# Chained attention blocks with convolutional linear attention and feed-forward, two batches

A Trainium2 kernel in raw Bass, and a series of changes to it. Each change is traced through the code, then its result is given.

The kernel takes two images of 128 channels by 256 positions through several attention stages, a convolutional linear attention and a feed-forward layer. The tensor engine writes products and transposes into eight PSUM banks, and in the early stages batch b uses banks 4b to 4b+3. The scalar and vector engines evacuate those banks and do exponentials, maxima and sums, while the Pool engine takes inverse roots and some additions. Each of these four engines runs its own tuples of (stage, batch) pairs, and a loop of 16 head steps cycles through shared banks and rings of buffers. Named semaphores, raised by the instruction that finishes a buffer, are what orders one engine against another.

## The inputs

The reference program's inputs, by name, type and shape:

~~~text
x: float32 [2, 128, 16, 16]
L0_conv_gamma: float32 [128]
L0_conv_beta: float32 [128]
L0_conv_wq: float32 [128, 128]
L0_conv_bq: float32 [128]
L0_conv_wk: float32 [128, 128]
L0_conv_bk: float32 [128]
L0_conv_wv: float32 [128, 128]
L0_conv_bv: float32 [128]
L0_conv_wp: float32 [128, 128]
L0_conv_bp: float32 [128]
L1_conv_Wq: float32 [16, 128]
L1_conv_bq: float32 [16]
L1_conv_Wk: float32 [16, 128]
L1_conv_bk: float32 [16]
L1_conv_Wv: float32 [128, 128]
L1_conv_bv: float32 [128]
L1_conv_gamma_pam: float32 [1]
L1_conv_gamma_cam: float32 [1]
L2_conv_Wq: float32 [192, 128]
L2_conv_Wk: float32 [192, 128]
L2_conv_Wv: float32 [128, 128]
L2_conv_Wout: float32 [128, 128]
L2_conv_bout: float32 [128]
L3_conv_norm_g: float32 [128, 1, 1]
L3_conv_q_w: float32 [128, 128]
L3_conv_q_dw: float32 [128, 1, 3, 3]
L3_conv_k_w: float32 [128, 128]
L3_conv_k_dw: float32 [128, 1, 3, 3]
L3_conv_v_w: float32 [128, 128]
L3_conv_v_dw: float32 [128, 1, 3, 3]
L3_conv_out_w: float32 [128, 128]
L3_conv_out_norm_g: float32 [128, 1, 1]
L3_conv_ff_g1: float32 [128, 1, 1]
L3_conv_ff_w1: float32 [256, 128]
L3_conv_ff_g2: float32 [256, 1, 1]
L3_conv_ff_w2: float32 [128, 256]
~~~

## The kernel

This version passes the check below. Parts that the changes do not touch are left out, as marked.

~~~python
import concourse.bass as bass
from concourse import mybir
from contextlib import ExitStack
NB = 2
C = 128
H = W = 16
N = H * W
NT = N // 128
CQ = C // 8
HEADS, D = 8, 16
QUAD = 32
HG = C // QUAD
NG = HEADS // HG
EMB = 64
HID = 2 * C
TAPS = 9
PARTS = 3
PAIRS = C // D
GN_GROUP = 4
EPS_GN, EPS_LN = 1e-6, 1e-5
PACK_A = [("gmean", C),
          ("gamma", 1), ("beta", 1), ("bq0", 1), ("bk0", 1), ("bv0", 1), ("bp0", 1),
# ... lines 23 to 25 left out
FIRST_A = PACK_A[:-5]
PACK_B = [("wqkT1", 2 * QUAD), ("wvT1", C),
          ("wqx", C), ("wkx", C), ("wqe", C), ("wke", C), ("emb", N), ("headcol", HEADS),
          ("wv2", C), ("wout", C)]
PACK_C = [("w1x1T", 3 * C), ("cmean", C), ("headmask", C), ("outwT", C), ("w1T", HID), ("w2T", HID), ("kdw", TAPS), ("vdw", TAPS)]
def places(pack):
    at, out = 0, {}
    for name, width in pack:
        out[name] = (at, at + width)
        at += width
    return out, at
def build(nc, x, pack_a, pack_b, pack_c, taps, out):
    fp32 = mybir.dt.float32
    ALU = mybir.AluOpType
    ACT = mybir.ActivationFunctionType
    AX = mybir.AxisListType
    with ExitStack() as ctx:
        def sb(name, shape):
            return ctx.enter_context(nc.sbuf_tensor(name, shape, fp32))
        def sb16(name, shape):
            return ctx.enter_context(nc.sbuf_tensor(name, shape, mybir.dt.bfloat16))
        def sem(name):
            return ctx.enter_context(nc.semaphore(name))
# ... lines 49 to 52 left out
        def A(name):
            return wa[:, at_a[name][0]:at_a[name][1]]
        def B(name):
            return wb[:, at_b[name][0]:at_b[name][1]]
        def K(name):
            return wc[:, at_c[name][0]:at_c[name][1]]
# ... lines 59 to 74 left out
        def per_batch(name, shape):
            return [sb(f"{name}_{b}", shape) for b in range(NB)]
# ... lines 77 to 104 left out
        stacks_dram = [nc.dram_tensor(f"stacks_{n}", (HEADS, D, PAIRS, N), mybir.dt.bfloat16, kind="Internal").ap() for n in "qk"]
# ... lines 106 to 110 left out
        LAG = 3
# ... lines 112 to 134 left out
        bank = [ctx.enter_context(nc.psum_tensor(f"bank{i}", [128, 512], fp32)) for i in range(8)]
        def tiles(t, n=NT):
            return t[:, :].rearrange("p (t c) -> p t c", t=n)
        LA, LB, LC, LD = (bank[6], bank[4]), (bank[3], bank[7]), (bank[2], bank[0]), (bank[5], bank[1])
        STEPS = NB * HEADS
        def head_of(u):
            b, n = divmod(u, HEADS)
            g, i = divmod(n, HG)
            return b, NG * i + g
        CENTRE_FIRST = [(0, 0), (0, -1)] + [(dy, dx) for dy in (-1, 0, 1) for dx in (-1, 0, 1) if (dy, dx) not in ((0, 0), (0, -1))]
        def tap(name, dy, dx):
            return K(name)[:, 3 * (dy + 1) + dx + 1:3 * (dy + 1) + dx + 2]
        def shifted(dy, dx):
            return ((slice(max(0, -dy), H - max(0, dy)), slice(max(0, -dx), W - max(0, dx))),
                    (slice(max(0, dy), H + min(0, dy)), slice(max(0, dx), W + min(0, dx))))
        NAMES = """a2_in warm_set vec a_in x_in b_in c_in tap_in zeroed mhalf_set wg_done conv_w wpv_p wpv_w bias0_w gbv_w outw_c w1g_w w1c_w
            w2g_w w2m_p w2c_w gin0_d g0_p ve0_d rstd0_d hn0_d q0_p k0_p v0_p q0_d k0_d v0_d s0_p max0_d e0_d
            rs0_d t0_p pT0_d rb0_p rb0_d pv0_p x1_d qk1_p v1_p q1_d k1_d v1_d s1_p max1_d e1_d rs1_d t1_p
            pT1_d rb1_p rb1_d pv1_p pam_d pamT_p pamT_d cen_p min_d ce_d ceT_p ceT_d co_p x2_d q2_p k2_p v2_p
            q2_d k2_d v2_d s2_p e2_d t2_p pT2e_d pT2o_d pv2_p rs2_d qh2_d rsx2_d f0_d f2_d rb2_p rb2_d o2_d w2_p
            x3_d x3T_p ve3_d rs3_d mean3_p xc3_d rb3_p f_d k3m_d ek_d ekT_p ekT_d v3_d qs_d eq_d qn_d qT_p qT_d
            ctx_p cm_d o3_p th_d s3_d yc_p yT_p ycg_d ve4_d rs4_d rb4_p x4_d x4T_p ve5_d rs5_d h_p h_d ve6_d
            rs6_d rb6_p rb6_d hT_p hT_d ff_p y_d emb_p emb_d v2_zeroed table_set stored part_d rest_d parts_d spilled stacks0_in stacks1_in max2_d k1x1_p v1x1_p vprod_d vsum_d v3_p q3_p""".split()
        s = {n: sem(n) for n in NAMES}
        block = ctx.enter_context(nc.Block())
        @block.sync
        def _(sp):
            sp.dma_start(x0[0][:, :], x[0].rearrange("c h w -> c (h w)")).then_inc(s["x_in"], 16)
            first = at_a[FIRST_A[-1][0]][1]
            sp.dma_start(wa[:, 0:first], pack_a[:, 0:first]).then_inc(s["a_in"], 16)
            sp.dma_start(wa[:, first:width_a], pack_a[:, first:width_a]).then_inc(s["a2_in"], 16)
            sp.dma_start(wb[:, :], pack_b).then_inc(s["b_in"], 16)
            sp.dma_start(wc[:, :], pack_c).then_inc(s["c_in"], 16)
            for n in range(2):
                sp.wait_ge(s["parts_d"], n + 1)
                rows = stacks_dram[n].rearrange("h d j n -> (h d) j n")
                for j in range(0, PAIRS, PARTS):
                    width = min(PARTS, PAIRS - j)
                    src = parts2[n][:, 0:width, :] if n else parts2[n][:, j // PARTS:j // PARTS + 1, :].broadcast_to([128, width, N])
                    sp.dma_start(rows[:, j:j + width, :], src).then_inc(s["spilled"], 16)
            sp.wait_ge(s["spilled"], 16 * 2 * -(-PAIRS // PARTS))
# ... lines 176 to 183 left out
        def _(pool):
# ... lines 185 to 189 left out
            def inverse_root(dst, src, ready, done, b, width):
                pool.wait_ge(ready, b + 1)
                nc.gpsimd.tensor_tensor(dst, src, mhalf[:, 0:width], ALU.pow).then_inc(done, 1)
# ... lines 193 to 213 left out
            def root(n, ready, done):
                return lambda b: inverse_root(rs3[b][:, n, :], ve3[b][:, n, :], ready, done, b, NT)
            root3, root4 = root(0, s["ve3_d"], s["rs3_d"]), root(1, s["ve4_d"], s["rs4_d"])
            root5, root6 = root(2, s["ve5_d"], s["rs5_d"]), root(3, s["ve6_d"], s["rs6_d"])
            def v_sums(first, last):
                def stage(b):
                    for n in range(first, last):
                        (oy, ox), (iy, ix) = shifted(*CENTRE_FIRST[n])
                        pool.wait_ge(s["vprod_d"], TAPS * b + n + 1)
                        if n > 1:
                            pool.wait_ge(s["vsum_d"], (TAPS - 1) * b + n - 1)
                        nc.gpsimd.tensor_add(vacc[b][:, oy, ox], vacc[b][:, oy, ox], vprod[n - 1][:, iy, ix]).then_inc(s["vsum_d"], 1)
                return stage
            def rs2_widen(b):
                pool.wait_ge(s["rs2_d"], b + 1)
                nc.gpsimd.tensor_copy(rsx2[b][:, :, :, :], rsum2[b][:, :, :].unsqueeze(3).broadcast_to([128, NT, HEADS, D])).then_inc(s["rsx2_d"], 1)
            for stage, b in ((rs2_widen, 0), (root3, 0), (v_sums(1, 7), 0), (root3, 1), (v_sums(7, TAPS), 0), (v_sums(1, TAPS), 1),
                             (root4, 0), (root4, 1), (root5, 0), (root5, 1), (root6, 0), (root6, 1)):
                stage(b)
        @block.scalar
        def _(act):
            act.dma_start(x0[1][:, :], x[1].rearrange("c h w -> c (h w)")).then_inc(s["x_in"], 16)
            act.dma_start(tapw[:, :], taps.partition_broadcast(128)).then_inc(s["tap_in"], 16)
            def exps(b, src, dst, nm, sums, max_d, e_d):
                act.wait_ge(max_d, b + 1)
                for t in range(NT):
                    nc.scalar.activation(dst[b][:, t, :], tiles(src)[:, t, :], ACT.Exp, bias=nm[:, t:t + 1],
                                         accum_out=sums[:, t:t + 1]).then_inc(e_d, 1)
            def k0_evac(b):
                act.wait_ge(s["k0_p"], b + 1)
                nc.scalar.activation(k0[b][:, :], bank[4 * b + 1][:, 0:N], ACT.Identity, bias=A("bk0")).then_inc(s["k0_d"], 1)
            def v0_evac(b):
                act.wait_ge(s["v0_p"], b + 1)
                nc.scalar.activation(v0[b][:, :, :], tiles(bank[4 * b + 2], 4)[:, 0:NT, :], ACT.Copy).then_inc(s["v0_d"], 1)
            def exps0(b):
                exps(b, bank[4 * b + 3], p0, nmax[b][:, 0:NT], psum_[b][:, 0:NT], s["max0_d"], s["e0_d"])
            def p0T_evac(b):
                act.wait_ge(s["t0_p"], b + 1)
                nc.scalar.activation(pT0[b][:, :, :], tiles(bank[4 * b]), ACT.Copy).then_inc(s["pT0_d"], 1)
            def rb0_evac(b):
                act.wait_ge(s["rb0_p"], b + 1)
                nc.scalar.activation(rb0[b][:, :], bank[4 * b + 1][:, 0:N], ACT.Copy).then_inc(s["rb0_d"], 1)
            def k1_evac(b):
                act.wait_ge(s["qk1_p"], b + 1)
                nc.scalar.activation(k1[b][:, :], bank[4 * b][QUAD:2 * QUAD, 0:N], ACT.Identity, bias=A("bk1")[0:QUAD, :]).then_inc(s["k1_d"], 1)
            def v1_evac(b):
                act.wait_ge(s["v1_p"], b + 1)
                nc.scalar.activation(v1[b][:, :, :], tiles(bank[4 * b + 3], 4)[:, 0:NT, :], ACT.Copy, scale=A("gpam")).then_inc(s["v1_d"], 1)
            def exps1(b):
                exps(b, bank[4 * b + 2], p1, nmax[b][:, NT:2 * NT], psum_[b][:, NT:2 * NT], s["max1_d"], s["e1_d"])
            def p1T_evac(b):
                act.wait_ge(s["t1_p"], b + 1)
                nc.scalar.activation(pT1[b][:, :, :], tiles(bank[4 * b]), ACT.Copy).then_inc(s["pT1_d"], 1)
            def rb1_evac(b):
                act.wait_ge(s["rb1_p"], b + 1)
                nc.scalar.activation(rb1[b][:, :], bank[4 * b + 1][:, 0:N], ACT.Copy).then_inc(s["rb1_d"], 1)
            def pamT_evac(b):
                act.wait_ge(s["pamT_p"], b + 1)
                nc.scalar.activation(pamT[b][:, :, :], tiles(bank[4 * b], 4)[:, 0:NT, :], ACT.Copy).then_inc(s["pamT_d"], 1)
            def energy_exp(b):
                act.wait_ge(s["min_d"], b + 1)
                nc.scalar.activation(ce[b][:, :], bank[4 * b + 1][:, 0:C], ACT.Exp, bias=cmin[b][:, :], scale=-1.0,
                                     accum_out=csum[b][:, :]).then_inc(s["ce_d"], 1)
            for stage, b in ((k0_evac, 0), (v0_evac, 0), (k0_evac, 1), (exps0, 0), (v0_evac, 1), (exps0, 1), (rb0_evac, 0), (p0T_evac, 1),
                             (rb0_evac, 1), (k1_evac, 0), (v1_evac, 0), (k1_evac, 1), (exps1, 0), (v1_evac, 1), (exps1, 1), (rb1_evac, 0),
                             (p1T_evac, 1), (rb1_evac, 1), (pamT_evac, 0), (pamT_evac, 1), (energy_exp, 0), (energy_exp, 1)):
                stage(b)
            for b in range(NB):
                act.wait_ge(s["v2_p"], b + 1)
                act.wait_ge(s["v2_zeroed"], b + 1)
                heads = tiles(bank[4 * b + 2], 4)[:, 0:NT, :].rearrange("p t (i e d) -> p t i e d", i=HG, e=NG)
                padded = v2[b][:, :, :].rearrange("p t (g i e d) -> p t g i e d", g=NG, i=HG, e=NG)
                for g in range(NG):
                    nc.scalar.activation(padded[:, :, g, :, g, :], heads[:, :, :, g, :], ACT.Copy).then_inc(s["v2_d"], 1)
            def head_exps(u):
                b, h = head_of(u)
                act.wait_ge(s["max2_d"], u + 1)
                if u >= P2_RING:
                    act.wait_ge(s["t2_p"], u - P2_RING + 1)
                for t in range(NT):
                    nc.scalar.activation(p2[u % P2_RING][:, t, :], tiles(bank[u % S2_BANKS])[:, t, :], ACT.Exp,
                                         bias=nmax2[b][:, h, t:t + 1], accum_out=sum2[b][:, t, h:h + 1]).then_inc(s["e2_d"], 1)
            def head_evac(u):
                act.wait_ge(s["t2_p"], u + 1)
                if u >= PT2_RING:
                    act.wait_ge(s["pv2_p"], (u - PT2_RING) // HG + 1)
                nc.scalar.activation(pT2[u % PT2_RING][:, :, :], tiles(bank[4 + u % T2_BANKS]), ACT.Copy).then_inc(s["pT2o_d"], 1)
            def rb2_evac(b):
                act.wait_ge(s["rb2_p"], b + 1)
                nc.scalar.activation(rb2[b][:, :], LA[b][:, 0:N], ACT.Copy).then_inc(s["rb2_d"], 1)
            def rs2_widen(b):
                act.wait_ge(s["rs2_d"], b + 1)
                nc.scalar.activation(rsx2[b][:, :, :, :], rsum2[b][:, :, :].unsqueeze(3).broadcast_to([128, NT, HEADS, D]),
                                     ACT.Copy).then_inc(s["rsx2_d"], 1)
            def shift_edges(b):
                act.wait_ge(s["f_d"], b + 1)
                act.wait_ge(s["zeroed"], 3 * NB)
                nc.scalar.activation(fsh[0][b][:, 1:H + 1, 1:W], fsh[1][b][:, 1:H + 1, 0:W - 1], ACT.Copy).then_inc(s["f0_d"], 1)
                nc.scalar.activation(fsh[2][b][:, 1:H + 1, 0:W - 1], fsh[1][b][:, 1:H + 1, 1:W], ACT.Copy).then_inc(s["f2_d"], 1)
            def v_products(first, last):
                def stage(b):
                    act.wait_ge(s["v1x1_p"], b + 1)
                    act.wait_ge(s["t2_p"], STEPS)
                    for n in range(first, last):
                        if b and n:
                            act.wait_ge(s["vsum_d"], n)
                        dst = vprod[n - 1] if n else vacc[b][:, :, :]
                        nc.scalar.activation(dst, LC[b][:, 0:N].rearrange("p (h w) -> p h w", h=H), ACT.Copy,
                                             scale=tap("vdw", *CENTRE_FIRST[n])).then_inc(s["vprod_d"], 1)
                return stage
            def q_exp(b):
                act.wait_ge(s["qs_d"], b + 1)
                nc.scalar.activation(eq[b][:, :, :, :], qs[b][:, :, :, :], ACT.Exp).then_inc(s["eq_d"], 1)
            def k_exp(b):
                act.wait_ge(s["k3m_d"], b + 1)
                nc.scalar.activation(ek[b][:, :], kc[b][:, :], ACT.Exp, bias=nmk[b][:, :],
                                     accum_out=sumk[b][:, :]).then_inc(s["ek_d"], 1)
            def ekT_evac(b):
                act.wait_ge(s["ekT_p"], b + 1)
                nc.scalar.activation(ekT[b][:, :, :], tiles(LB[b], 4)[:, 0:NT, :], ACT.Copy).then_inc(s["ekT_d"], 1)
            def v3_evac(b):
                act.wait_ge(s["v3_p"], b + 1)
                nc.scalar.activation(v3[b][:, :, :], tiles(LD[b], 4)[:, 0:NT, :], ACT.Copy).then_inc(s["v3_d"], 1)
            def qT_evac(b):
                act.wait_ge(s["qT_p"], b + 1)
                nc.scalar.activation(qT[b][:, :], LB[b][:, 0:N], ACT.Copy).then_inc(s["qT_d"], 1)
            def o3_tanh(b):
                act.wait_ge(s["o3_p"], b + 1)
                nc.scalar.activation(th[b][:, :], LA[b][:, 0:N], ACT.Tanh, scale=0.5).then_inc(s["th_d"], 1)
            def yc_evac(b):
                act.wait_ge(s["yc_p"], b + 1)
                nc.scalar.activation(ycg[b][:, :], LC[b][:, 0:N], ACT.Copy, scale=A("out_norm_g")).then_inc(s["ycg_d"], 1)
            def gelu_table(b):
                act.wait_ge(s["mhalf_set"], 1)
                nc.scalar.activation(gelu_first[:, :], mhalf[:, 0:1], ACT.Gelu).then_inc(s["table_set"], 1)
            def gelu(b):
                act.wait_ge(s["rs5_d"], b + 1)
                act.wait_ge(s["h_p"], b + 1)
                for t in range(NT):
                    nc.scalar.activation(h3[b][:, t, :], tiles(LD[b])[:, t, :], ACT.Gelu,
                                         scale=rs3[b][:, 2, t:t + 1]).then_inc(s["h_d"], 1)
            def hT_evac(b):
                act.wait_ge(s["hT_p"], b + 1)
                nc.scalar.activation(hT3[b][:, :, :], tiles(LC[b]), ACT.Copy).then_inc(s["hT_d"], 1)
            def rb6_evac(b):
                act.wait_ge(s["rb6_p"], b + 1)
                nc.scalar.activation(rb4[b][:, :], LB[b][:, 0:N], ACT.Copy).then_inc(s["rb6_d"], 1)
            def first_parts(b):
                act.wait_ge(s["q2_d"], NB)
                act.wait_ge(s["k2_d"], NB)
                for n, src in enumerate((q2[1], k2[1])):
                    nc.scalar.activation(parts2[n][:, 0, :], src[:, :], ACT.Copy).then_inc(s["part_d"], 1)
            def second_parts(b):
                for n in range(2):
                    act.wait_ge(s["rest_d"], n + 1)
                    nc.scalar.activation(parts2[n][:, 1, :], rest2[n][:, :], ACT.Copy).then_inc(s["part_d"], 1)
            first_parts(1)
            between = {0: second_parts, 11: rb2_evac, 17: shift_edges}
            for u in range(STEPS + LAG):
                if u >= LAG and (u - LAG) % 2:
                    head_evac(u - LAG)
                if u < STEPS:
                    head_exps(u)
                if u in between:
                    between[u](0)
            for stage, b in ((rs2_widen, 1), (v_products(0, 4), 0), (rb2_evac, 1), (v_products(4, TAPS), 0), (k_exp, 0),
                             (shift_edges, 1), (q_exp, 0), (v_products(0, 4), 1), (ekT_evac, 0), (v_products(4, TAPS), 1), (qT_evac, 0), (v3_evac, 0),
                             (k_exp, 1), (q_exp, 1), (ekT_evac, 1), (v3_evac, 1), (qT_evac, 1), (o3_tanh, 0),
                             (o3_tanh, 1), (gelu_table, 1), (yc_evac, 0), (yc_evac, 1), (gelu, 0), (gelu, 1), (hT_evac, 0), (hT_evac, 1), (rb6_evac, 0), (rb6_evac, 1)):
                stage(b)
        @block.vector
        def _(dve):
            counts = {}
            def vec_done(name):
                counts.setdefault(name, []).append(sum(len(c) for c in counts.values()) + 1)
            def vec_at(name, nth):
                return counts[name][nth - 1]
            def vec_last(name):
                return counts[name][-1]
# ... lines 393 to 403 left out
            def row_max(b, scores, ready, nm, max_d):
                dve.wait_ge(ready, b + 1)
                nc.vector.tensor_reduce(nm, tiles(scores), AX.X, ALU.max, negate=True).then_inc(max_d, 1)
            nc.vector.memset(warm[:, :], 0.0).then_inc(s["warm_set"], 1)
            for b in range(NB):
# ... lines 409 to 442 left out
            nc.vector.tensor_add(bias0[:, :], bank[3][:, C:C + 1], A("bp0")).then_inc(s["bias0_w"], 1)
            def q0_evac(b):
                dve.wait_ge(s["q0_p"], b + 1)
                nc.vector.tensor_scalar(q0[b][:, :], bank[4 * b][:, 0:N], A("bq0"), float(C) ** -0.5,
                                        ALU.add, ALU.mult).then_inc(s["q0_d"], 1)
            def xb0_sum(b):
                dve.wait_ge(s["bias0_w"], 1)
                nc.vector.tensor_scalar_add(xb0[b][:, :], x0[b][:, :], bias0[:, :]).then_inc(s["vec"], 1)
                vec_done("xb0")
            def max0(b):
                row_max(b, bank[4 * b + 3], s["s0_p"], nmax[b][:, 0:NT], s["max0_d"])
            def sums0(b):
                dve.wait_ge(s["e0_d"], NT * (b + 1))
                nc.vector.reciprocal(rsum0[b][:, :], psum_[b][:, 0:NT]).then_inc(s["rs0_d"], 1)
            def p0T_evac(b):
                dve.wait_ge(s["t0_p"], b + 1)
                nc.vector.tensor_copy(pT0[b][:, :, :], tiles(bank[4 * b])).then_inc(s["pT0_d"], 1)
            def centre_ff(b):
                dve.wait_ge(s["w2m_p"], 1)
                nc.vector.tensor_sub(w1c[:, :], w1g[:, :], bank[5][:, 0:HID]).then_inc(s["w1c_w"], 1)
                for j in range(2):
                    nc.vector.scalar_tensor_tensor(w2c[:, j, :], bank[5][:, HID:HID + C], -0.5, w2g[:, j, :],
                                                   ALU.mult, ALU.add).then_inc(s["w2c_w"], 1)
            def x1_sum(b):
                dve.wait_ge(s["pv0_p"], b + 1)
                dve.wait_ge(s["rb0_d"], b + 1)
# ... lines 469 to 472 left out
                nc.vector.tensor_add(x1[b][:, :], t0[b][:, :], xb0[b][:, :]).then_inc(s["x1_d"], 1)
            def q1_evac(b):
                dve.wait_ge(s["qk1_p"], b + 1)
                nc.vector.tensor_scalar_add(q1[b][:, :], bank[4 * b][0:QUAD, 0:N], A("bq1")[0:QUAD, :]).then_inc(s["q1_d"], 1)
            def xb1_sum(b):
                if b == 0:
                    nc.vector.tensor_mul(gbv[:, :], A("gpam"), A("bv1")).then_inc(s["gbv_w"], 1)
# ... lines 480 to 482 left out
                vec_done("xb1")
            def max1(b):
                row_max(b, bank[4 * b + 2], s["s1_p"], nmax[b][:, NT:2 * NT], s["max1_d"])
            def sums1(b):
                dve.wait_ge(s["e1_d"], NT * (b + 1))
                nc.vector.reciprocal(rsum1[b][:, :], psum_[b][:, NT:2 * NT]).then_inc(s["rs1_d"], 1)
            def p1T_evac(b):
                dve.wait_ge(s["t1_p"], b + 1)
                nc.vector.tensor_copy(pT1[b][:, :, :], tiles(bank[4 * b])).then_inc(s["pT1_d"], 1)
            def embedding_evac(b):
                dve.wait_ge(s["emb_p"], 1)
                nc.vector.tensor_scalar(qe2[:, :], bank[5][:, 0:N], D ** -0.5, None, ALU.mult).then_inc(s["vec"], 1)
                vec_done("qe2")
                nc.vector.tensor_copy(ke2[:, :], bank[5][:, N:2 * N]).then_inc(s["emb_d"], 1)
            def pam_sum(b):
                dve.wait_ge(s["pv1_p"], b + 1)
                dve.wait_ge(s["rb1_d"], b + 1)
                nc.vector.tensor_mul(t1[b][:, :], bank[4 * b + 3][:, 0:N], rb1[b][:, :]).then_inc(s["vec"], 1)
                vec_done("n1")
                dve.wait_ge(s["vec"], vec_at("n1", b + 1))
                dve.wait_ge(s["vec"], vec_at("xb1", b + 1))
                nc.vector.tensor_add(pam[b][:, :], t1[b][:, :], xb1[b][:, :]).then_inc(s["pam_d"], 1)
            def energy_min(b):
                dve.wait_ge(s["cen_p"], b + 1)
                nc.vector.tensor_reduce(cmin[b][:, :], bank[4 * b + 1][:, 0:C], AX.X, ALU.min).then_inc(s["min_d"], 1)
            def ce_scale(b):
                dve.wait_ge(s["ce_d"], b + 1)
                nc.vector.reciprocal(cscale[b][:, 0:1], csum[b][:, :]).then_inc(s["vec"], 1)
                vec_done("cr")
                dve.wait_ge(s["vec"], vec_at("cr", b + 1))
                nc.vector.tensor_mul(cscale[b][:, 1:2], cscale[b][:, 0:1], A("gcam")).then_inc(s["vec"], 1)
                vec_done("cs")
            def ceT_evac(b):
                dve.wait_ge(s["ceT_p"], b + 1)
                nc.vector.tensor_copy(ceT[b][:, :], bank[4 * b + 2][:, 0:C]).then_inc(s["ceT_d"], 1)
            def x2_sum(b):
                dve.wait_ge(s["co_p"], b + 1)
                dve.wait_ge(s["vec"], vec_at("cs", b + 1))
                nc.vector.scalar_tensor_tensor(x2[b][:, :], bank[4 * b + 3][:, 0:N], cscale[b][:, 1:2], pam[b][:, :],
                                               ALU.mult, ALU.add).then_inc(s["x2_d"], 1)
            for stage, b in ((q0_evac, 0), (q0_evac, 1), (xb0_sum, 0), (xb0_sum, 1), (max0, 0), (sums0, 0), (max0, 1), (p0T_evac, 0),
                             (sums0, 1), (centre_ff, 0), (x1_sum, 0), (q1_evac, 0), (x1_sum, 1), (q1_evac, 1), (xb1_sum, 0), (max1, 0), (xb1_sum, 1),
                             (sums1, 0), (max1, 1), (p1T_evac, 0), (sums1, 1), (embedding_evac, 0), (pam_sum, 0), (pam_sum, 1),
                             (energy_min, 0), (energy_min, 1), (ce_scale, 0), (ceT_evac, 0), (ce_scale, 1), (ceT_evac, 1), (x2_sum, 0), (x2_sum, 1)):
                stage(b)
            for b in range(NB):
                dve.wait_ge(s["k2_p"], b + 1)
                dve.wait_ge(s["emb_d"], 1)
                nc.vector.tensor_add(k2[b][:, :], bank[4 * b + 1][:, 0:N], ke2[:, :]).then_inc(s["k2_d"], 1)
                dve.wait_ge(s["q2_p"], b + 1)
                nc.vector.scalar_tensor_tensor(q2[b][:, :], bank[4 * b][:, 0:N], D ** -0.5, qe2[:, :], ALU.mult, ALU.add).then_inc(s["q2_d"], 1)
            for b in range(NB):
                dve.wait_ge(s["x2_d"], b + 1)
                nc.vector.tensor_scalar_add(xb2[b][:, :], x2[b][:, :], A("bout")).then_inc(s["vec"], 1)
                vec_done("xb2")
            def head_max(u):
                b, h = head_of(u)
                dve.wait_ge(s["s2_p"], u + 1)
                nc.vector.tensor_reduce(nmax2[b][:, h, :], tiles(bank[u % S2_BANKS]), AX.X, ALU.max, negate=True).then_inc(s["max2_d"], 1)
            def head_evac(u):
                dve.wait_ge(s["t2_p"], u + 1)
                if u >= PT2_RING:
                    dve.wait_ge(s["pv2_p"], (u - PT2_RING) // HG + 1)
                nc.vector.tensor_copy(pT2[u % PT2_RING][:, :, :], tiles(bank[4 + u % T2_BANKS])).then_inc(s["pT2e_d"], 1)
            def head_sums(b):
                dve.wait_ge(s["e2_d"], NT * HEADS * (b + 1))
                nc.vector.reciprocal(rsum2[b][:, :, :], sum2[b][:, :, :]).then_inc(s["rs2_d"], 1)
            def o2_norm(b):
                dve.wait_ge(s["rb2_d"], b + 1)
                dve.wait_ge(s["pv2_p"], NG * (b + 1))
                nc.vector.tensor_mul(o2[b][:, :], bank[4 * b + 3][:, 0:N], rb2[b][:, :]).then_inc(s["o2_d"], 1)
            def x3_sum(b):
                dve.wait_ge(s["w2_p"], b + 1)
                dve.wait_ge(s["vec"], vec_at("xb2", b + 1))
                nc.vector.tensor_add(x3[b][:, :], LA[b][:, 0:N], xb2[b][:, :]).then_inc(s["x3_d"], 1)
            def x3_stats(b):
                norm_stats(b, 0, lambda t: tiles(LA[b], 4)[:, t, :], s["x3T_p"], s["ve3_d"], lambda t: b + 1)
                dve.wait_ge(s["mean3_p"], b + 1)
                nc.vector.tensor_sub(xc3[b][:, :], x3[b][:, :], LB[b][:, 0:N]).then_inc(s["xc3_d"], 1)
# ... lines 562 to 591 left out
            def k_taps_0(b):
                k_taps(b, 0, 3)
            def k_taps_3(b):
                k_taps(b, 3, 6)
            def k_taps_6(b):
                k_taps(b, 6, 8)
            def k_taps_8(b):
                k_taps(b, 8, TAPS)
            def heads(t, b):
                return t[b][:, :, :].unsqueeze(3).broadcast_to([128, NT, HEADS, D])
# ... lines 602 to 624 left out
            def context(b):
                dve.wait_ge(s["ctx_p"], b + 1)
                dve.wait_ge(s["vec"], vec_at("rk", b + 1))
                nc.vector.scalar_tensor_tensor(cm[b][:, :], LC[b][:, 0:C], rsk[b][:, 1:2], K("headmask"),
                                               ALU.mult, ALU.mult).then_inc(s["cm_d"], 1)
            def silu(b):
                dve.wait_ge(s["th_d"], b + 1)
                nc.vector.scalar_tensor_tensor(s3[b][:, :], th[b][:, :], 1.0, LA[b][:, 0:N],
                                               ALU.add, ALU.mult).then_inc(s["s3_d"], 1)
            def y_stats(b):
                norm_stats(b, 1, lambda t: tiles(LD[b], 4)[:, t, :], s["yT_p"], s["ve4_d"], lambda t: b + 1)
# ... lines 636 to 642 left out
            def x4_stats(b):
                norm_stats(b, 2, lambda t: tiles(LA[b], 4)[:, t, :], s["x4T_p"], s["ve5_d"], lambda t: b + 1)
            def h_stats(b):
                norm_stats(b, 3, lambda t: h3[b][:, t, :], s["h_d"], s["ve6_d"], lambda t: NT * b + t + 1)
# ... lines 647 to 653 left out
            def rests(b):
                for n, src in enumerate((q2[1], k2[1])):
                    dve.wait_ge(s["part_d"], n + 1)
                    nc.vector.tensor_sub(rest2[n][:, :], src[:, :], parts2[n][:, 0, :]).then_inc(s["rest_d"], 1)
            def third_parts(b):
                for n in range(2):
                    dve.wait_ge(s["part_d"], n + 3)
                    nc.vector.tensor_sub(parts2[n][:, 2, :], rest2[n][:, :], parts2[n][:, 1, :]).then_inc(s["parts_d"], 1)
# ... lines 662 to 686 left out
        def _(pe):
            def spread(dst, rows, width=128):
                return nc.tensor.transpose(dst, rows, ident)
# ... lines 690 to 697 left out
            def keep_clock(n, dst):
                for _ in range(n):
                    nc.tensor.matmul(dst[:, :], warm[:, 0:128], warm[:, :], start=True, stop=True)
# ... lines 701 to 709 left out
            nc.tensor.matmul(bank[3][:, C:C + 1], A("wpT0"), A("bv0"), start=True, stop=True).then_inc(s["wpv_p"], 1)
            def q0_product(b):
                pe.wait_ge(s["hn0_d"], b + 1)
                nc.tensor.matmul(bank[4 * b][:, 0:N], A("wqT0"), hn0[b][:, :], start=True, stop=True).then_inc(s["q0_p"], 1)
            def k0_product(b):
                nc.tensor.matmul(bank[4 * b + 1][:, 0:N], A("wkT0"), hn0[b][:, :], start=True, stop=True).then_inc(s["k0_p"], 1)
            def v0_product(b):
                pe.wait_ge(s["wpv_w"], 1)
                for t in range(NT):
                    last = nc.tensor.matmul(bank[4 * b + 2][:, t * C:(t + 1) * C], hn0[b][:, t * 128:(t + 1) * 128], wpvT[:, :],
                                            start=True, stop=True)
                last.then_inc(s["v0_p"], 1)
            def scores0(b):
                pe.wait_ge(s["q0_d"], b + 1)
                pe.wait_ge(s["k0_d"], b + 1)
# ... lines 725 to 728 left out
                last.then_inc(s["s0_p"], 1)
            def ff_means(b):
                pe.wait_ge(s["c_in"], 16)
                pe.wait_ge(s["w1g_w"], 1)
# ... lines 733 to 737 left out
                last.then_inc(s["w2m_p"], 1)
            def p0_transposes(b):
                transposes(bank[4 * b], p0[b], s["t0_p"], s["e0_d"], NT * b)
            def row_scale(b, rs, rb_p):
                for t in range(NT):
                    last = spread(bank[4 * b + 1][:, t * 128:(t + 1) * 128], rs[b][:, t:t + 1].broadcast_to([128, 128]))
                last.then_inc(rb_p, 1)
            def scale0(b):
                pe.wait_ge(s["rs0_d"], b + 1)
                if b == 1:
                    pe.wait_ge(s["w2c_w"], 2)
                row_scale(b, rsum0, s["rb0_p"])
            def mix0(b):
                pe.wait_ge(s["v0_d"], b + 1)
                pe.wait_ge(s["pT0_d"], b + 1)
                for i in range(NT):
                    last = nc.tensor.matmul(bank[4 * b + 2][:, 0:N], v0[b][:, i, :], pT0[b][:, i, :], start=(i == 0), stop=(i == NT - 1))
                last.then_inc(s["pv0_p"], 1)
            def qk1_product(b):
                pe.wait_ge(s["b_in"], 16)
                pe.wait_ge(s["x1_d"], b + 1)
                nc.tensor.matmul(bank[4 * b][0:2 * QUAD, 0:N], B("wqkT1"), x1[b][:, :], start=True, stop=True).then_inc(s["qk1_p"], 1)
            def v1_product(b):
                for t in range(NT):
                    last = nc.tensor.matmul(bank[4 * b + 3][:, t * C:(t + 1) * C], x1[b][:, t * 128:(t + 1) * 128], B("wvT1"),
                                            start=True, stop=True)
                last.then_inc(s["v1_p"], 1)
            def scores1(b):
                pe.wait_ge(s["q1_d"], b + 1)
                pe.wait_ge(s["k1_d"], b + 1)
                for t in range(NT):
                    last = nc.tensor.matmul(tiles(bank[4 * b + 2])[:, t, :], q1[b][:, t * 128:(t + 1) * 128], k1[b][:, :],
                                            start=True, stop=True)
                last.then_inc(s["s1_p"], 1)
            def embedding(b):
                for n, we in enumerate(("wqe", "wke")):
                    last = nc.tensor.matmul(bank[5][:, n * N:(n + 1) * N], B(we)[0:EMB, :], B("emb")[0:EMB, :], start=True, stop=True)
                last.then_inc(s["emb_p"], 1)
            def p1_transposes(b):
                transposes(bank[4 * b], p1[b], s["t1_p"], s["e1_d"], NT * b)
            def scale1(b):
                pe.wait_ge(s["rs1_d"], b + 1)
                if b == 1:
                    pe.wait_ge(s["emb_d"], 1)
                row_scale(b, rsum1, s["rb1_p"])
            def mix1(b):
                pe.wait_ge(s["v1_d"], b + 1)
                pe.wait_ge(s["pT1_d"], b + 1)
                for i in range(NT):
                    last = nc.tensor.matmul(bank[4 * b + 3][:, 0:N], v1[b][:, i, :], pT1[b][:, i, :], start=(i == 0), stop=(i == NT - 1))
                last.then_inc(s["pv1_p"], 1)
            def pam_transposes(b):
                pe.wait_ge(s["pam_d"], b + 1)
                for t in range(NT):
                    last = nc.tensor.transpose(bank[4 * b][:, t * C:(t + 1) * C], pam[b][:, t * 128:(t + 1) * 128], ident)
                last.then_inc(s["pamT_p"], 1)
            def energy(b):
                pe.wait_ge(s["pamT_d"], b + 1)
                for t in range(NT):
                    last = nc.tensor.matmul(bank[4 * b + 1][:, 0:C], pamT[b][:, t, :], pamT[b][:, t, :],
                                            start=(t == 0), stop=(t == NT - 1))
                last.then_inc(s["cen_p"], 1)
            def ce_transpose(b):
                pe.wait_ge(s["ce_d"], b + 1)
                nc.tensor.transpose(bank[4 * b + 2][:, 0:C], ce[b][:, :], ident).then_inc(s["ceT_p"], 1)
            def co_product(b):
                pe.wait_ge(s["ceT_d"], b + 1)
                nc.tensor.matmul(bank[4 * b + 3][:, 0:N], ceT[b][:, :], pam[b][:, :], start=True, stop=True).then_inc(s["co_p"], 1)
            def qk2(b):
                pe.wait_ge(s["x2_d"], b + 1)
                for n, (wx, done) in enumerate((("wkx", s["k2_p"]), ("wqx", s["q2_p"]))):
                    nc.tensor.matmul(bank[4 * b + 1 - n][:, 0:N], B(wx), x2[b][:, :], start=True, stop=True).then_inc(done, 1)
            def v2_product(b):
                for t in range(NT):
                    last = nc.tensor.matmul(bank[4 * b + 2][:, t * C:(t + 1) * C], x2[b][:, t * 128:(t + 1) * 128], B("wv2"),
                                            start=True, stop=True)
                last.then_inc(s["v2_p"], 1)
            for stage, b in ((q0_product, 0), (k0_product, 0), (v0_product, 0), (q0_product, 1), (scores0, 0), (k0_product, 1),
                             (v0_product, 1), (scores0, 1), (p0_transposes, 0), (ff_means, 0), (scale0, 0), (mix0, 0), (p0_transposes, 1),
                             (mix0, 1), (scale0, 1),
                             (qk1_product, 0), (v1_product, 0), (qk1_product, 1), (scores1, 0), (v1_product, 1), (scores1, 1),
                             (p1_transposes, 0), (embedding, 0), (scale1, 0), (mix1, 0), (p1_transposes, 1), (mix1, 1), (scale1, 1),
                             (pam_transposes, 0), (energy, 0), (pam_transposes, 1), (energy, 1), (ce_transpose, 0), (ce_transpose, 1),
                             (co_product, 0), (co_product, 1), (qk2, 0), (v2_product, 0), (qk2, 1)):
                stage(b)
            def head_scores(u):
                b, h = head_of(u)
                if u < S2_BANKS:
                    pe.wait_ge((s["q2_d"], s["k2_d"], s["v2_d"])[u], (1, 1, NG)[u])
                else:
                    pe.wait_ge(s["e2_d"], NT * (u - S2_BANKS + 1))
                if b == 0:
                    pe.wait_ge(s["k2_d"], 1)
                    pe.wait_ge(s["qh2_d"], u + 1)
                    queries, keys = qh2, k2[b][:, :]
                else:
                    pe.wait_ge(s[f"stacks{h % NG}_in"], 16 * 2)
                    queries, keys = stack2[0], stack2[1][:, h, :]
                for t in range(NT):
                    last = nc.tensor.matmul(tiles(bank[u % S2_BANKS])[:, t, :], queries[:, h, t * 128:(t + 1) * 128], keys,
                                            start=True, stop=True)
                last.then_inc(s["s2_p"], 1)
            def head_transposes(u):
# ... lines 841 to 843 left out
                else:
                    pe.wait_ge(s["pT2e_d"] if u % 2 == 0 else s["pT2o_d"], (u - T2_BANKS) // 2 + 1)
                transposes(bank[4 + u % T2_BANKS], p2[u % P2_RING], s["t2_p"])
            def group_mix(grp):
# ... lines 848 to 858 left out
            def keep_before_v(b):
                keep_clock(3, LD[b][:, :])
            def keep_before_rb4(b):
                keep_clock(3, LB[b][:, :])
            def keep_before_rb6(b):
                keep_clock(3, LB[b][:, :])
            def last_mix(b):
                group_mix(NG * (b + 1) - 1)
            def column_spread(dst, rows, done):
                for t in range(NT):
                    last = spread(dst[:, t * 128:(t + 1) * 128], rows(t))
                last.then_inc(done, 1)
            def rb2_spread(b):
                pe.wait_ge(s["rsx2_d"], b + 1)
                pe.wait_ge(s["v2_d"], NG * NB)
                column_spread(LA[b], lambda t: rsx2[b][:, t, :, :].rearrange("p h d -> p (h d)"), s["rb2_p"])
            def w2_out(b):
                pe.wait_ge(s["o2_d"], b + 1)
                nc.tensor.matmul(LA[b][:, 0:N], B("wout"), o2[b][:, :], start=True, stop=True).then_inc(s["w2_p"], 1)
# ... lines 878 to 883 left out
            def rb3_spread(b):
                pe.wait_ge(s["rs3_d"], b + 1)
                column_spread(LA[b], lambda t: rs3[b][:, 0, t:t + 1].broadcast_to([128, 128]), s["rb3_p"])
            def k_1x1(b):
                pe.wait_ge(s["f_d"], b + 1)
                nc.tensor.matmul(LB[b][:, 0:N], wg[:, 0:C], fsh[1][b][:, 1:H + 1, :].rearrange("p h w -> p (h w)"),
                                 start=True, stop=True).then_inc(s["k1x1_p"], 1)
# ... lines 891 to 902 left out
            def conv_q0(b):
                conv(LA[b], b, 0, s["q3_p"])
            def conv_q1(b):
                conv(LA[b], b, 1, s["q3_p"])
            def v_1x1(b):
                nc.tensor.matmul(LC[b][:, 0:N], wg[:, 2 * C:3 * C], fsh[1][b][:, 1:H + 1, :].rearrange("p h w -> p (h w)"),
                                 start=True, stop=True).then_inc(s["v1x1_p"], 1)
# ... lines 910 to 916 left out
            def ek_transposes(b):
                pe.wait_ge(s["ek_d"], b + 1)
                for t in range(NT):
                    last = nc.tensor.transpose(LB[b][:, t * C:(t + 1) * C], ek[b][:, t * 128:(t + 1) * 128], ident)
                last.then_inc(s["ekT_p"], 1)
# ... lines 922 to 934 left out
            def o3_product(b):
                pe.wait_ge(s["cm_d"], b + 1)
                pe.wait_ge(s["qT_d"], b + 1)
                nc.tensor.matmul(LA[b][:, 0:N], cm[b][:, :], qT[b][:, :], start=True, stop=True).then_inc(s["o3_p"], 1)
# ... lines 939 to 946 left out
            def rb4_spread(b):
                pe.wait_ge(s["rs4_d"], b + 1)
                column_spread(LB[b], lambda t: rs3[b][:, 1, t:t + 1].broadcast_to([128, 128]), s["rb4_p"])
# ... lines 950 to 958 left out
            def h_transposes(b):
                pe.wait_ge(s["h_d"], NT * (b + 1))
                transposes(LC[b], h3[b], s["hT_p"])
# ... lines 962 to 966 left out
            def rb6_spread(b):
                pe.wait_ge(s["rs6_d"], b + 1)
                column_spread(LB[b], lambda t: rs3[b][:, 3, t:t + 1].broadcast_to([128, 128]), s["rb6_p"])
# ... lines 970 to 1009 left out
    def pad(w):
        return np.concatenate([w, np.zeros((w.shape[0], QUAD - w.shape[1]), f)], axis=1)
# ... lines 1012 to 1042 left out
def kernel(**inputs):
# ... lines 1044 to 1049 left out
    for name, a in _layout(inputs).items():
        a = _np.ascontiguousarray(a)
        arrays[f"in_{name}"] = a
        args.append(nc.dram_tensor(f"in_{name}", a.shape, _mybir.dt.from_np(a.dtype), kind="ExternalInput").ap())
    args.append(nc.dram_tensor("out_0", (NB, C, H, W), _mybir.dt.float32, kind="ExternalOutput").ap())
# ... lines 1055 to 1057 left out
~~~

## The check

Each version is built for the chip and then run in the instruction-level simulator with its race detector on. The run must end, and the outputs must be finite and agree with the reference within bounds. A version can fail by a data race (a PSUM bank conflict among them), a semaphore race, a deadlock, NaN or inf, wrong values, a read of memory that it has not written, or a refusal by the build. The simulator fills memory that was never written with NaN and refuses most reads of bytes that still belong to an earlier tile.

## Change 1, to the kernel above

~~~diff
--- before.py
+++ after.py
@@ -274,8 +274,8 @@
                 act.wait_ge(s["min_d"], b + 1)
                 nc.scalar.activation(ce[b][:, :], bank[4 * b + 1][:, 0:C], ACT.Exp, bias=cmin[b][:, :], scale=-1.0,
                                      accum_out=csum[b][:, :]).then_inc(s["ce_d"], 1)
-            for stage, b in ((k0_evac, 0), (v0_evac, 0), (k0_evac, 1), (exps0, 0), (v0_evac, 1), (exps0, 1), (rb0_evac, 0), (p0T_evac, 1),
-                             (rb0_evac, 1), (k1_evac, 0), (v1_evac, 0), (k1_evac, 1), (exps1, 0), (v1_evac, 1), (exps1, 1), (rb1_evac, 0),
+            for stage, b in ((k0_evac, 0), (v0_evac, 0), (k0_evac, 1), (exps0, 0), (exps0, 1), (v0_evac, 1), (rb0_evac, 0), (p0T_evac, 1),
+                             (rb0_evac, 1), (k1_evac, 0), (v1_evac, 0), (k1_evac, 1), (exps1, 0), (exps1, 1), (v1_evac, 1), (rb1_evac, 0),
                              (p1T_evac, 1), (rb1_evac, 1), (pamT_evac, 0), (pamT_evac, 1), (energy_exp, 0), (energy_exp, 1)):
                 stage(b)
             for b in range(NB):
@@ -367,8 +367,7 @@
                 for n in range(2):
                     act.wait_ge(s["rest_d"], n + 1)
                     nc.scalar.activation(parts2[n][:, 1, :], rest2[n][:, :], ACT.Copy).then_inc(s["part_d"], 1)
-            first_parts(1)
-            between = {0: second_parts, 11: rb2_evac, 17: shift_edges}
+            between = {0: first_parts, 1: second_parts, 11: rb2_evac, 17: shift_edges}
             for u in range(STEPS + LAG):
                 if u >= LAG and (u - LAG) % 2:
                     head_evac(u - LAG)
@@ -520,9 +519,9 @@
                 dve.wait_ge(s["vec"], vec_at("cs", b + 1))
                 nc.vector.scalar_tensor_tensor(x2[b][:, :], bank[4 * b + 3][:, 0:N], cscale[b][:, 1:2], pam[b][:, :],
                                                ALU.mult, ALU.add).then_inc(s["x2_d"], 1)
-            for stage, b in ((q0_evac, 0), (q0_evac, 1), (xb0_sum, 0), (xb0_sum, 1), (max0, 0), (sums0, 0), (max0, 1), (p0T_evac, 0),
-                             (sums0, 1), (centre_ff, 0), (x1_sum, 0), (q1_evac, 0), (x1_sum, 1), (q1_evac, 1), (xb1_sum, 0), (max1, 0), (xb1_sum, 1),
-                             (sums1, 0), (max1, 1), (p1T_evac, 0), (sums1, 1), (embedding_evac, 0), (pam_sum, 0), (pam_sum, 1),
+            for stage, b in ((q0_evac, 0), (q0_evac, 1), (xb0_sum, 0), (max0, 0), (xb0_sum, 1), (max0, 1), (sums0, 0), (p0T_evac, 0),
+                             (centre_ff, 0), (sums0, 1), (x1_sum, 0), (x1_sum, 1), (q1_evac, 0), (q1_evac, 1), (xb1_sum, 0), (xb1_sum, 1), (max1, 0),
+                             (max1, 1), (sums1, 0), (p1T_evac, 0), (embedding_evac, 0), (sums1, 1), (pam_sum, 0), (pam_sum, 1),
                              (energy_min, 0), (energy_min, 1), (ce_scale, 0), (ceT_evac, 0), (ce_scale, 1), (ceT_evac, 1), (x2_sum, 0), (x2_sum, 1)):
                 stage(b)
             for b in range(NB):
@@ -812,11 +811,11 @@
                     last = nc.tensor.matmul(bank[4 * b + 2][:, t * C:(t + 1) * C], x2[b][:, t * 128:(t + 1) * 128], B("wv2"),
                                             start=True, stop=True)
                 last.then_inc(s["v2_p"], 1)
-            for stage, b in ((q0_product, 0), (k0_product, 0), (v0_product, 0), (q0_product, 1), (scores0, 0), (k0_product, 1),
-                             (v0_product, 1), (scores0, 1), (p0_transposes, 0), (ff_means, 0), (scale0, 0), (mix0, 0), (p0_transposes, 1),
-                             (mix0, 1), (scale0, 1),
-                             (qk1_product, 0), (v1_product, 0), (qk1_product, 1), (scores1, 0), (v1_product, 1), (scores1, 1),
-                             (p1_transposes, 0), (embedding, 0), (scale1, 0), (mix1, 0), (p1_transposes, 1), (mix1, 1), (scale1, 1),
+            for stage, b in ((q0_product, 0), (k0_product, 0), (v0_product, 0), (q0_product, 1), (k0_product, 1), (scores0, 0),
+                             (scores0, 1), (v0_product, 1), (ff_means, 0), (p0_transposes, 0), (scale0, 0), (p0_transposes, 1), (mix0, 0), (scale0, 1),
+                             (mix0, 1),
+                             (qk1_product, 0), (v1_product, 0), (qk1_product, 1), (scores1, 0), (scores1, 1), (v1_product, 1), (embedding, 0),
+                             (p1_transposes, 0), (scale1, 0), (p1_transposes, 1), (mix1, 0), (scale1, 1), (mix1, 1),
                              (pam_transposes, 0), (energy, 0), (pam_transposes, 1), (energy, 1), (ce_transpose, 0), (ce_transpose, 1),
                              (co_product, 0), (co_product, 1), (qk2, 0), (v2_product, 0), (qk2, 1)):
                 stage(b)
~~~

The change reorders stages across batches on the scalar, vector and tensor engines and moves `first_parts` and `second_parts` into `head_exps` steps 0 and 1. Two things are to be checked: whether the vector engine can reach `head_max(0)` and `head_max(1)` without a `part_d` count issued after them, and whether `pT0_d` and `pT1_d` reaching 1 guarantees that `pT0[0]` and `pT1[0]` are written.

`between = {0: first_parts, 1: second_parts, 11: rb2_evac, 17: shift_edges}` puts two `part_d` counts behind `head_exps(0)` and two behind `head_exps(1)`, which await `max2_d` at 1 and 2. `head_max` itself awaits only `s2_p`. The calls of `rests` and `third_parts` are not printed, and the second place decides earlier.

`pT0_d` has two incrementers, one count each: the vector engine's `p0T_evac(0)` and the scalar engine's `p0T_evac(1)`. The tensor queue now holds `(p0_transposes, 0), (scale0, 0), (p0_transposes, 1), (mix0, 0)`, so `t0_p` reaches 2 ahead of `mix0(0)`. The scalar copy sits behind `rb0_evac(0)`, which leads back through `scale0(0)` to `sums0(0)`. On the vector queue `sums0(0)` precedes `p0T_evac(0)`, so no wait orders the two copies.

At `mix0(0)`, `pe.wait_ge(s["pT0_d"], b + 1)` asks for 1, which either copy can supply. If batch 1's copy comes first, the matmul can read `pT0[0]` before it is written. `pT1_d` has the same fault at `mix1(0)`, which stands later in the queue.

Verdict: it fails with a semaphore race.

Result: the version failed with a semaphore race.

~~~text
SemaphoreRace: PE (I-911) waits for semaphore $138 pT0_d >= 1, which can be met by DVE (I-478) (incremented it to 1) and also by Activation (I-209) (incremented it to 2): on hardware the wait may pass after either.
~~~

## Change 2, to the kernel above

This one passes the check and is taken as given; a later change starts from it.

~~~diff
--- before.py
+++ after.py
@@ -150,7 +150,7 @@
         NAMES = """a2_in warm_set vec a_in x_in b_in c_in tap_in zeroed mhalf_set wg_done conv_w wpv_p wpv_w bias0_w gbv_w outw_c w1g_w w1c_w
             w2g_w w2m_p w2c_w gin0_d g0_p ve0_d rstd0_d hn0_d q0_p k0_p v0_p q0_d k0_d v0_d s0_p max0_d e0_d
             rs0_d t0_p pT0_d rb0_p rb0_d pv0_p x1_d qk1_p v1_p q1_d k1_d v1_d s1_p max1_d e1_d rs1_d t1_p
-            pT1_d rb1_p rb1_d pv1_p pam_d pamT_p pamT_d cen_p min_d ce_d ceT_p ceT_d co_p x2_d q2_p k2_p v2_p
+            pT1_d pT0b_d pT1b_d rb1_p rb1_d pv1_p pam_d pamT_p pamT_d cen_p min_d ce_d ceT_p ceT_d co_p x2_d q2_p k2_p v2_p
             q2_d k2_d v2_d s2_p e2_d t2_p pT2e_d pT2o_d pv2_p rs2_d qh2_d rsx2_d f0_d f2_d rb2_p rb2_d o2_d w2_p
             x3_d x3T_p ve3_d rs3_d mean3_p xc3_d rb3_p f_d k3m_d ek_d ekT_p ekT_d v3_d qs_d eq_d qn_d qT_p qT_d
             ctx_p cm_d o3_p th_d s3_d yc_p yT_p ycg_d ve4_d rs4_d rb4_p x4_d x4T_p ve5_d rs5_d h_p h_d ve6_d
@@ -249,7 +249,7 @@
                 exps(b, bank[4 * b + 3], p0, nmax[b][:, 0:NT], psum_[b][:, 0:NT], s["max0_d"], s["e0_d"])
             def p0T_evac(b):
                 act.wait_ge(s["t0_p"], b + 1)
-                nc.scalar.activation(pT0[b][:, :, :], tiles(bank[4 * b]), ACT.Copy).then_inc(s["pT0_d"], 1)
+                nc.scalar.activation(pT0[b][:, :, :], tiles(bank[4 * b]), ACT.Copy).then_inc(s["pT0b_d"], 1)
             def rb0_evac(b):
                 act.wait_ge(s["rb0_p"], b + 1)
                 nc.scalar.activation(rb0[b][:, :], bank[4 * b + 1][:, 0:N], ACT.Copy).then_inc(s["rb0_d"], 1)
@@ -263,7 +263,7 @@
                 exps(b, bank[4 * b + 2], p1, nmax[b][:, NT:2 * NT], psum_[b][:, NT:2 * NT], s["max1_d"], s["e1_d"])
             def p1T_evac(b):
                 act.wait_ge(s["t1_p"], b + 1)
-                nc.scalar.activation(pT1[b][:, :, :], tiles(bank[4 * b]), ACT.Copy).then_inc(s["pT1_d"], 1)
+                nc.scalar.activation(pT1[b][:, :, :], tiles(bank[4 * b]), ACT.Copy).then_inc(s["pT1b_d"], 1)
             def rb1_evac(b):
                 act.wait_ge(s["rb1_p"], b + 1)
                 nc.scalar.activation(rb1[b][:, :], bank[4 * b + 1][:, 0:N], ACT.Copy).then_inc(s["rb1_d"], 1)
@@ -274,8 +274,8 @@
                 act.wait_ge(s["min_d"], b + 1)
                 nc.scalar.activation(ce[b][:, :], bank[4 * b + 1][:, 0:C], ACT.Exp, bias=cmin[b][:, :], scale=-1.0,
                                      accum_out=csum[b][:, :]).then_inc(s["ce_d"], 1)
-            for stage, b in ((k0_evac, 0), (v0_evac, 0), (k0_evac, 1), (exps0, 0), (v0_evac, 1), (exps0, 1), (rb0_evac, 0), (p0T_evac, 1),
-                             (rb0_evac, 1), (k1_evac, 0), (v1_evac, 0), (k1_evac, 1), (exps1, 0), (v1_evac, 1), (exps1, 1), (rb1_evac, 0),
+            for stage, b in ((k0_evac, 0), (v0_evac, 0), (k0_evac, 1), (exps0, 0), (exps0, 1), (v0_evac, 1), (rb0_evac, 0), (p0T_evac, 1),
+                             (rb0_evac, 1), (k1_evac, 0), (v1_evac, 0), (k1_evac, 1), (exps1, 0), (exps1, 1), (v1_evac, 1), (rb1_evac, 0),
                              (p1T_evac, 1), (rb1_evac, 1), (pamT_evac, 0), (pamT_evac, 1), (energy_exp, 0), (energy_exp, 1)):
                 stage(b)
             for b in range(NB):
@@ -367,8 +367,7 @@
                 for n in range(2):
                     act.wait_ge(s["rest_d"], n + 1)
                     nc.scalar.activation(parts2[n][:, 1, :], rest2[n][:, :], ACT.Copy).then_inc(s["part_d"], 1)
-            first_parts(1)
-            between = {0: second_parts, 11: rb2_evac, 17: shift_edges}
+            between = {0: first_parts, 1: second_parts, 11: rb2_evac, 17: shift_edges}
             for u in range(STEPS + LAG):
                 if u >= LAG and (u - LAG) % 2:
                     head_evac(u - LAG)
@@ -520,9 +519,9 @@
                 dve.wait_ge(s["vec"], vec_at("cs", b + 1))
                 nc.vector.scalar_tensor_tensor(x2[b][:, :], bank[4 * b + 3][:, 0:N], cscale[b][:, 1:2], pam[b][:, :],
                                                ALU.mult, ALU.add).then_inc(s["x2_d"], 1)
-            for stage, b in ((q0_evac, 0), (q0_evac, 1), (xb0_sum, 0), (xb0_sum, 1), (max0, 0), (sums0, 0), (max0, 1), (p0T_evac, 0),
-                             (sums0, 1), (centre_ff, 0), (x1_sum, 0), (q1_evac, 0), (x1_sum, 1), (q1_evac, 1), (xb1_sum, 0), (max1, 0), (xb1_sum, 1),
-                             (sums1, 0), (max1, 1), (p1T_evac, 0), (sums1, 1), (embedding_evac, 0), (pam_sum, 0), (pam_sum, 1),
+            for stage, b in ((q0_evac, 0), (q0_evac, 1), (xb0_sum, 0), (max0, 0), (xb0_sum, 1), (max0, 1), (sums0, 0), (p0T_evac, 0),
+                             (centre_ff, 0), (sums0, 1), (x1_sum, 0), (x1_sum, 1), (q1_evac, 0), (q1_evac, 1), (xb1_sum, 0), (xb1_sum, 1), (max1, 0),
+                             (max1, 1), (sums1, 0), (p1T_evac, 0), (embedding_evac, 0), (sums1, 1), (pam_sum, 0), (pam_sum, 1),
                              (energy_min, 0), (energy_min, 1), (ce_scale, 0), (ceT_evac, 0), (ce_scale, 1), (ceT_evac, 1), (x2_sum, 0), (x2_sum, 1)):
                 stage(b)
             for b in range(NB):
@@ -749,7 +748,7 @@
                 row_scale(b, rsum0, s["rb0_p"])
             def mix0(b):
                 pe.wait_ge(s["v0_d"], b + 1)
-                pe.wait_ge(s["pT0_d"], b + 1)
+                pe.wait_ge(s["pT0b_d"] if b else s["pT0_d"], 1)
                 for i in range(NT):
                     last = nc.tensor.matmul(bank[4 * b + 2][:, 0:N], v0[b][:, i, :], pT0[b][:, i, :], start=(i == 0), stop=(i == NT - 1))
                 last.then_inc(s["pv0_p"], 1)
@@ -782,7 +781,7 @@
                 row_scale(b, rsum1, s["rb1_p"])
             def mix1(b):
                 pe.wait_ge(s["v1_d"], b + 1)
-                pe.wait_ge(s["pT1_d"], b + 1)
+                pe.wait_ge(s["pT1b_d"] if b else s["pT1_d"], 1)
                 for i in range(NT):
                     last = nc.tensor.matmul(bank[4 * b + 3][:, 0:N], v1[b][:, i, :], pT1[b][:, i, :], start=(i == 0), stop=(i == NT - 1))
                 last.then_inc(s["pv1_p"], 1)
~~~

## Change 3, on top of change 2

~~~diff
--- before.py
+++ after.py
@@ -274,8 +274,8 @@
                 act.wait_ge(s["min_d"], b + 1)
                 nc.scalar.activation(ce[b][:, :], bank[4 * b + 1][:, 0:C], ACT.Exp, bias=cmin[b][:, :], scale=-1.0,
                                      accum_out=csum[b][:, :]).then_inc(s["ce_d"], 1)
-            for stage, b in ((k0_evac, 0), (v0_evac, 0), (k0_evac, 1), (exps0, 0), (exps0, 1), (v0_evac, 1), (rb0_evac, 0), (p0T_evac, 1),
-                             (rb0_evac, 1), (k1_evac, 0), (v1_evac, 0), (k1_evac, 1), (exps1, 0), (exps1, 1), (v1_evac, 1), (rb1_evac, 0),
+            for stage, b in ((k0_evac, 0), (v0_evac, 0), (k0_evac, 1), (exps0, 0), (v0_evac, 1), (exps0, 1), (rb0_evac, 0), (p0T_evac, 1),
+                             (rb0_evac, 1), (k1_evac, 0), (v1_evac, 0), (k1_evac, 1), (exps1, 0), (v1_evac, 1), (exps1, 1), (rb1_evac, 0),
                              (p1T_evac, 1), (rb1_evac, 1), (pamT_evac, 0), (pamT_evac, 1), (energy_exp, 0), (energy_exp, 1)):
                 stage(b)
             for b in range(NB):
@@ -811,11 +811,11 @@
                     last = nc.tensor.matmul(bank[4 * b + 2][:, t * C:(t + 1) * C], x2[b][:, t * 128:(t + 1) * 128], B("wv2"),
                                             start=True, stop=True)
                 last.then_inc(s["v2_p"], 1)
-            for stage, b in ((q0_product, 0), (k0_product, 0), (v0_product, 0), (q0_product, 1), (scores0, 0), (k0_product, 1),
-                             (v0_product, 1), (scores0, 1), (p0_transposes, 0), (ff_means, 0), (scale0, 0), (mix0, 0), (p0_transposes, 1),
-                             (mix0, 1), (scale0, 1),
-                             (qk1_product, 0), (v1_product, 0), (qk1_product, 1), (scores1, 0), (v1_product, 1), (scores1, 1),
-                             (p1_transposes, 0), (embedding, 0), (scale1, 0), (mix1, 0), (p1_transposes, 1), (mix1, 1), (scale1, 1),
+            for stage, b in ((q0_product, 0), (k0_product, 0), (v0_product, 0), (q0_product, 1), (k0_product, 1), (scores0, 0),
+                             (scores0, 1), (v0_product, 1), (ff_means, 0), (p0_transposes, 0), (scale0, 0), (p0_transposes, 1), (mix0, 0), (scale0, 1),
+                             (mix0, 1),
+                             (qk1_product, 0), (v1_product, 0), (qk1_product, 1), (scores1, 0), (scores1, 1), (v1_product, 1), (embedding, 0),
+                             (p1_transposes, 0), (scale1, 0), (p1_transposes, 1), (mix1, 0), (scale1, 1), (mix1, 1),
                              (pam_transposes, 0), (energy, 0), (pam_transposes, 1), (energy, 1), (ce_transpose, 0), (ce_transpose, 1),
                              (co_product, 0), (co_product, 1), (qk2, 0), (v2_product, 0), (qk2, 1)):
                 stage(b)
~~~

The change returns the scalar engine to `v0_evac(1)` and `v1_evac(1)` ahead of the second batch's exponentials, and reorders the tensor engine's stages across batches. Two things are to be checked: whether `mix0(0)` and `mix1(0)`, now after the second batch's transposes, wait on evacuations of their own batch, and whether `v0_p` and `v1_p` reach 2 without needing `exps0(1)` or `exps1(1)`.

`mix0` waits with `pe.wait_ge(s["pT0b_d"] if b else s["pT0_d"], 1)`. `pT0_d` has one incrementer, the vector engine's `p0T_evac(0)`, and `pT0b_d` has one, the scalar engine's `p0T_evac(1)`. `t0_p` now reaches 2 ahead of `mix0(0)`, yet a batch 1 copy cannot raise the count it awaits. `mix1` selects between `pT1_d` and `pT1b_d`, again with one incrementer each. The transposes use `bank[0]` and `bank[4]`, which `qk1_product` rewrites only behind both `mix0` stages. The first place holds.

`v0_evac(1)` awaits `v0_p` at 2 ahead of `exps0(1)`. `v0_product(1)` follows `scores0(1)`, which needs `q0_d` and `k0_d` at 2; `k0_evac(1)` stands ahead of `exps0(0)`. `v1_product(1)` follows `scores1(1)`, which needs `q1_d` and `k1_d` at 2. `k1_evac(1)` stands ahead of `exps1(0)`, and `q1_evac(1)` ahead of `max1(0)`. That chain includes `exps0(1)`, which is already earlier in the scalar queue, and never `exps1(1)`. Both counts are reached.

Verdict: it passes the check.

Result: the version passed the check.

## Change 4, on top of change 3

~~~diff
--- before.py
+++ after.py
@@ -274,8 +274,8 @@
                 act.wait_ge(s["min_d"], b + 1)
                 nc.scalar.activation(ce[b][:, :], bank[4 * b + 1][:, 0:C], ACT.Exp, bias=cmin[b][:, :], scale=-1.0,
                                      accum_out=csum[b][:, :]).then_inc(s["ce_d"], 1)
-            for stage, b in ((k0_evac, 0), (v0_evac, 0), (k0_evac, 1), (exps0, 0), (v0_evac, 1), (exps0, 1), (rb0_evac, 0), (p0T_evac, 1),
-                             (rb0_evac, 1), (k1_evac, 0), (v1_evac, 0), (k1_evac, 1), (exps1, 0), (v1_evac, 1), (exps1, 1), (rb1_evac, 0),
+            for stage, b in ((k0_evac, 0), (v0_evac, 0), (k0_evac, 1), (exps0, 0), (exps0, 1), (v0_evac, 1), (rb0_evac, 0), (p0T_evac, 1),
+                             (rb0_evac, 1), (k1_evac, 0), (v1_evac, 0), (k1_evac, 1), (exps1, 0), (exps1, 1), (v1_evac, 1), (rb1_evac, 0),
                              (p1T_evac, 1), (rb1_evac, 1), (pamT_evac, 0), (pamT_evac, 1), (energy_exp, 0), (energy_exp, 1)):
                 stage(b)
             for b in range(NB):
@@ -519,9 +519,9 @@
                 dve.wait_ge(s["vec"], vec_at("cs", b + 1))
                 nc.vector.scalar_tensor_tensor(x2[b][:, :], bank[4 * b + 3][:, 0:N], cscale[b][:, 1:2], pam[b][:, :],
                                                ALU.mult, ALU.add).then_inc(s["x2_d"], 1)
-            for stage, b in ((q0_evac, 0), (q0_evac, 1), (xb0_sum, 0), (max0, 0), (xb0_sum, 1), (max0, 1), (sums0, 0), (p0T_evac, 0),
-                             (centre_ff, 0), (sums0, 1), (x1_sum, 0), (x1_sum, 1), (q1_evac, 0), (q1_evac, 1), (xb1_sum, 0), (xb1_sum, 1), (max1, 0),
-                             (max1, 1), (sums1, 0), (p1T_evac, 0), (embedding_evac, 0), (sums1, 1), (pam_sum, 0), (pam_sum, 1),
+            for stage, b in ((q0_evac, 0), (q0_evac, 1), (xb0_sum, 0), (xb0_sum, 1), (max0, 0), (sums0, 0), (max0, 1), (p0T_evac, 0),
+                             (sums0, 1), (centre_ff, 0), (x1_sum, 0), (q1_evac, 0), (x1_sum, 1), (q1_evac, 1), (xb1_sum, 0), (max1, 0), (xb1_sum, 1),
+                             (sums1, 0), (max1, 1), (p1T_evac, 0), (sums1, 1), (embedding_evac, 0), (pam_sum, 0), (pam_sum, 1),
                              (energy_min, 0), (energy_min, 1), (ce_scale, 0), (ceT_evac, 0), (ce_scale, 1), (ceT_evac, 1), (x2_sum, 0), (x2_sum, 1)):
                 stage(b)
             for b in range(NB):
~~~

The change moves the scalar engine's `exps0(1)` and `exps1(1)` ahead of `v0_evac(1)` and `v1_evac(1)`, and restores the vector engine's earlier stage order. Two things are to be checked: whether `sums1(0)` ahead of `max1(1)` and `q1_evac(0)` ahead of `x1_sum(1)` leave no circular wait, and whether `scale0(1)` and `scale1(1)` write `bank[5]` only after `centre_ff` and `embedding_evac` have read it.

`sums1(0)` awaits `e1_d` at 2 from `exps1(0)`, which needs `max1_d` at 1; `max1(0)` stands earlier on the vector queue. `exps1(1)`, which needs `max1(1)`, comes after `exps1(0)` on the scalar queue. `q1_evac(0)` awaits `qk1_p` at 1 from `qk1_product(0)`, behind `scale0(1)` and `mix0(1)`. Those need `rs0_d` 2, `w2c_w` 2, `v0_d` 2 and `pT0b_d` 1. `sums0(1)` and `centre_ff` precede `x1_sum(0)`, and the scalar copies need nothing from `x1_sum(1)`. The first tensor wait for `x1_d` at 2 is in `qk1_product(1)`, behind `qk1_product(0)`. No circle closes.

`centre_ff` reads `bank[5]` three times, and its last two instructions bring `w2c_w` to 2, which `scale0(1)` awaits. `embedding_evac` reads the two halves of `bank[5]`, and its second instruction raises `emb_d`, which `scale1(1)` awaits. The Trainium skill's PSUM page makes VectorE's queue strict FIFO, so the earlier reads come first. `sums0(1)` and `sums1(1)`, now ahead of these stages, await only `e0_d` and `e1_d` at 4 from the exponentials. Both places hold.

Verdict: it passes the check.

Result: the version passed the check.

## Change 5, on top of change 3

~~~diff
--- before.py
+++ after.py
@@ -274,8 +274,8 @@
                 act.wait_ge(s["min_d"], b + 1)
                 nc.scalar.activation(ce[b][:, :], bank[4 * b + 1][:, 0:C], ACT.Exp, bias=cmin[b][:, :], scale=-1.0,
                                      accum_out=csum[b][:, :]).then_inc(s["ce_d"], 1)
-            for stage, b in ((k0_evac, 0), (v0_evac, 0), (k0_evac, 1), (exps0, 0), (v0_evac, 1), (exps0, 1), (rb0_evac, 0), (p0T_evac, 1),
-                             (rb0_evac, 1), (k1_evac, 0), (v1_evac, 0), (k1_evac, 1), (exps1, 0), (v1_evac, 1), (exps1, 1), (rb1_evac, 0),
+            for stage, b in ((k0_evac, 0), (v0_evac, 0), (k0_evac, 1), (exps0, 0), (exps0, 1), (v0_evac, 1), (rb0_evac, 0), (p0T_evac, 1),
+                             (rb0_evac, 1), (k1_evac, 0), (v1_evac, 0), (k1_evac, 1), (exps1, 0), (exps1, 1), (v1_evac, 1), (rb1_evac, 0),
                              (p1T_evac, 1), (rb1_evac, 1), (pamT_evac, 0), (pamT_evac, 1), (energy_exp, 0), (energy_exp, 1)):
                 stage(b)
             for b in range(NB):
~~~

The change moves the scalar engine's `exps0(1)` and `exps1(1)` ahead of `v0_evac(1)` and `v1_evac(1)`, leaving the other engines alone. Two things are to be checked: whether `max0_d` and `max1_d` reach 2 without needing `v0_d` or `v1_d` at 2, and whether `mix0(1)` and `mix1(1)` overwrite `bank[6]` and `bank[7]` only after the delayed evacuations have read them.

`exps0(1)` awaits `max0_d` at 2. `max0(1)` needs `s0_p` at 2 from `scores0(1)`, which awaits `q0_d` and `k0_d` at 2; `k0_evac(1)` is third in the scalar tuple, ahead of both exponentials. `v0_d` at 2 is awaited in `mix0(1)`, which stands behind `scores0(1)`. `exps1(1)` awaits `max1_d` at 2, hence `scores1(1)` with `q1_d` and `k1_d` at 2. `k1_evac(1)` stands ahead of `exps1(0)`. That chain does pass through `mix0(1)`, but `v0_evac(1)` still precedes `k1_evac(0)`. `v1_d` at 2 is awaited only by `mix1(1)`, further on. The maxima are reached.

`v0_product(1)` fills columns 0 to 255 of `bank[6]`, and `v0_evac(1)` reads them. `mix0(1)` writes the same columns after `pe.wait_ge(s["v0_d"], b + 1)`, here 2. Only `v0_evac` raises `v0_d`, once per batch, so 2 means that the read is complete. In `bank[7]`, `v1_product(1)` writes, `v1_evac(1)` reads and brings `v1_d` to 2, and `mix1(1)` awaits that 2. Both overwrites follow the evacuations.

Verdict: it passes the check.

Result: the version passed the check.
